# A change to a kernel

A Trainium2 kernel in Tile. Each change is traced through the code before it is run; then its result is given, and at the end why.

## The kernel

This version passes the check below. Parts that the changes do not touch are left out, as marked.

~~~python
import math
from contextlib import ExitStack
import concourse.bass as bass
import concourse.tile as tile
from concourse import mybir
from concourse._compat import with_exitstack
from concourse.masks import make_identity
F32 = mybir.dt.float32
BF = mybir.dt.bfloat16
I32 = mybir.dt.int32
F16 = mybir.dt.float16
U8 = mybir.dt.uint8
# ... lines 13 to 17 left out
P = 128
EPS = 1e-5
ALPHA, MU = 0.01, 2.5
ZS = MU * (1.0 - ALPHA) * math.sqrt(2.0)
GC = (1.0 - ALPHA) / ZS
LIN = ALPHA / GC
SUP = 8
GRP = 4
WIN = 42
PARTS = (59, 59, 59, 59, 48, 37, 27, 20, 16, 7)
SENT_LAST = 2
BUFS = 3
SIGMA = 5.8
ROW = P + 1
# ... lines 32 to 35 left out
def gnn_kernel(
# ... lines 37 to 43 left out
    f_t: bass.AP,
# ... lines 45 to 48 left out
    b_f2: bass.AP,
# ... lines 50 to 54 left out
):
    nc = tc.nc
    N, D = x.shape
    R, E = f_t.shape
    NT = E // P
    assert D == P and E % P == 0
    NB = (N + P - 1) // P
# ... lines 62 to 66 left out
    sups = chunks(NT, SUP)
    NS = len(sups)
    PER = SUP // GRP
    NG = (NT + GRP - 1) // GRP
    eps_of, left = [], NS
    for n in PARTS:
        n = min(n, left)
        if n:
            eps_of.append((NS - left, n))
            left -= n
    if left:
        eps_of[-1] = (eps_of[-1][0], eps_of[-1][1] + left)
    EPOCHS = len(eps_of)
    CAP, ZMIN = [], []
    for a, n in eps_of:
        mean = n * SUP * P * P / N
        dev = SIGMA * math.sqrt(mean)
        CAP.append(math.ceil((mean + dev) / P) * P)
        ZMIN.append(max(0, math.floor((mean - dev) / ZP) * ZP) if len(ZMIN) < BUFS else 0)
    assert all(c <= CAP[k % BUFS] for k, c in enumerate(CAP)) and (EPOCHS - 1) // BUFS < GRP
    Q = [c // P for c in CAP]
    ROWS = 2 * max(Q)
    SPAN = [ROWS // q for q in Q]
    assert all(NB * c < 1 << 24 and c < BIG - 1 for c in CAP)
    const = ctx.enter_context(tc.tile_pool(name="const", bufs=1))
    dram = ctx.enter_context(tc.tile_pool(name="dram", bufs=1, space=bass.MemoryType.DRAM))
    h_dram = dram.tile([N + P, 3 * D], BF, name="h_dram")
    rel_dram = dram.tile([1, E], U8, name="rel_dram")
# ... lines 95 to 100 stand in the diff
    ones1 = const.tile([1, P], F32, name="ones1")
    pcol = const.tile([P, 1], F32, name="pcol")
    nc.gpsimd.iota(pcol, pattern=[[0, 1]], base=0, channel_multiplier=1,
                   allow_small_or_imprecise_dtypes=True)
    prow = const.tile([P, 1], F32, name="prow")
    late = const.tile([P, 1], F32, name="late")
    nrow = const.tile([P, 1], F32, name="nrow")
    pneg = const.tile([P, 1], F32, name="pneg")
    def rows_in_thirds():
        nc.vector.tensor_scalar(prow, pcol, float(WIN), -float(WIN), op0=ALU.is_ge, op1=ALU.mult)
        nc.vector.tensor_add(prow, prow, pcol)
        nc.vector.tensor_scalar(late, pcol, float(2 * WIN), -float(WIN), op0=ALU.is_ge, op1=ALU.mult)
        nc.vector.tensor_add(prow, prow, late)
        nc.vector.tensor_scalar(nrow, prow, -1.0, None, op0=ALU.mult)
    irow = const.tile([P, P], F32, name="irow")
    nc.gpsimd.iota(irow, pattern=[[1, P]], base=0, channel_multiplier=0,
                   allow_small_or_imprecise_dtypes=True)
    make_identity(nc, ident)
# ... lines 119 to 123 left out
    def early_constants():
# ... lines 125 to 127 left out
        nc.vector.tensor_scalar(lift, ident, BIG, None, op0=ALU.mult)
        nc.vector.scalar_tensor_tensor(tri, irow, pcol, lift, op0=ALU.is_gt, op1=ALU.add)
        nc.vector.tensor_sub(rest_h, ones_h, tri)
        nc.vector.tensor_scalar(pneg, pcol, -1.0, None, op0=ALU.mult)
# ... lines 132 to 138 left out
    EARLY = eps_of[-SENT_LAST][0]
    kept_tile = EARLY * SUP
    ix_kept = const.tile([P, NT - kept_tile], I32, name="ix_kept")
    kept_rows = dram.tile([P, NT - kept_tile, ROW], F32, name="kept_rows")
    hi_f = const.tile([P, NT], F32, name="hi_f")
    lo_w = const.tile([P, NT + NT % 2], BF, name="lo_b")
    lo_b = lo_w[:, 0:NT]
    w_sb = const.tile([P, NT], F32, name="w_sb")
    base_i = const.tile([1, NG], I32, name="base_i")
    agg = const.tile([P, NB * P], F32, name="agg")
    w_in = const.tile([P, P], F32, name="w_in")
    w_f1 = const.tile([P, P], F32, name="w_f1")
    w_f2 = const.tile([P, P], F32, name="w_f2")
    b2 = const.tile([P, 1], F32, name="b2")
    b1 = const.tile([P, 1], F32, name="b1")
    bz = const.tile([P, 1], F32, name="bz")
    mark = const.tile([P, GRP], F32, name="mark")
# ... lines 156 to 161 stand in the diff
    def clear(k, c, engine):
        b, n = cleans[c]
        if b == NB - 1:
            m = CAP[k] * ROW // ZP
            rows = bufs[k][b * CAP[k]:(b + 1) * CAP[k], :].rearrange("(p s) r -> p (s r)", p=ZP)
            for o, w in chunks(m, zero.shape[1]):
                engine.dma_start(rows[:, o:o + w], zero[:, :w])
            return None
        m = (CAP[k] - ZMIN[k]) * ROW // ZP
        rows = bufs[k][b * CAP[k]:(b + n) * CAP[k], :].rearrange("(b c) r -> b c r", c=CAP[k])[:, ZMIN[k]:, :]
        return engine.dma_start(rows.rearrange("b (p s) r -> p b (s r)", p=ZP),
                                zero[:, :n * m].rearrange("p (b m) -> p b m", b=n))
    HEAD = 4
    BY = 50
    x_sb = agg.rearrange("p (b d) -> p b d", d=D)
# ... lines 177 to 186 left out
    def scaled_means(a, b):
        nc.vector.reciprocal(rstd[:, a:b], rstd[:, a:b])
        nc.vector.scalar_tensor_tensor(down[:, a:b], mv[:, a:b, 0], -1.0, rstd[:, a:b], op0=ALU.mult, op1=ALU.mult)
    def rows_of_h(b, n, xn, xt, left, hs, psum):
        def normed():
            for j in range(n):
                nc.scalar.activation(xn[:, j], x_sb[:, b + j, :], AF.Identity, scale=rstd[:, b + j:b + j + 1],
                                     bias=down[:, b + j:b + j + 1])
        def turned():
            pt = kept[0] = psum("pt")
            for j in range(n):
                nc.tensor.transpose(pt[:, j, :], xn[:, j], ident)
        def cut():
            nc.scalar.activation(xt[:, :n], kept[0][:, :n], AF.Relu)
        def product():
            ph = kept[0] = psum("ph")
            for j in range(n):
                nc.tensor.matmul(ph[:, j, :], xt[:, j, :], w_in, start=True, stop=True)
# ... lines 205 to 207 left out
        def first_copy():
            nc.scalar.activation(hs[:, :n, 0, :], kept[0][:, :n], AF.Copy)
        def first_rest():
            nc.vector.tensor_sub(left[:, :n], kept[0][:, :n], hs[:, :n, 0, :])
        def other_parts():
            nc.scalar.activation(hs[:, :n, 1, :], left[:, :n], AF.Copy)
            nc.vector.tensor_sub(hs[:, :n, 2, :], left[:, :n], hs[:, :n, 1, :])
# ... lines 215 to 217 left out
        return [normed, turned, cut, product, first_part, other_parts, first_copy, first_rest]
    whole = (NB - 1) // GRP * GRP
    units = [(b, n, P) for b, n in chunks(whole - GRP, GRP)]
    units += [(whole - GRP, GRP // 2, P), (whole - GRP // 2, GRP // 2, P)]
    units += [(whole + b, n, P) for b, n in chunks(NB - 1 - whole, GRP)] + [(NB - 1, 1, LASTB)]
# ... lines 223 to 234 left out
    def half(unit, po, ge):
        w = width(unit)
        nc.tensor.matmul(po[:, :w], w_o1, agg[:, unit[0] * P:unit[0] * P + w], start=True, stop=True)
        nc.scalar.activation(ge[:, :w], po[:, :w], AF.Gelu, scale=ZS / LIN, bias=bz)
    def bent(unit, po, ge, sm):
        w = width(unit)
        nc.vector.tensor_add(sm[:, :w], po[:, :w], ge[:, :w])
    def rest(unit, sm, py):
        b, n, rows = unit
        for j in range(n):
            nc.tensor.matmul(py[:rows, j, :], sm[:, j * P:j * P + rows], w_o2, start=True, stop=True)
# ... lines 246 to 252 left out
    with tc.tile_pool(name="ld", bufs=4) as ld, \
            tc.tile_pool(name="edge", bufs=2) as edge, \
            tc.tile_pool(name="cnt", bufs=3) as cnt, \
            tc.tile_pool(name="msg", bufs=6) as msg, \
            tc.tile_pool(name="row", bufs=4) as rowp, \
            tc.tile_pool(name="ps1", bufs=1, space=PSUM) as ps1, \
# ... lines 259 to 261 left out
        NF = 3
        fbufs = [ld.tile([P, SUP * P], F32, name=f"f{i}", bufs=1) for i in range(NF)]
        def fill(i, engine):
            engine.memset(fbufs[i], 1.0)
        FEW = 10 * SUP
        def parts_tile():
            return edge.tile([P, GRP, 3, D], BF, name="hs")
        early = (eps_of[0][1] + 3) * PER
        banks = ["pg0", "pg1"]
        pu_names = ["pu"]
        def bank(name):
            banks.append(banks.pop(0))
            return ps1.tile([P, GRP, P], F32, name=banks[-1])
# ... lines 275 to 281 left out
        def head_of(c):
# ... lines 283 to 301 left out
            def spread():
                pb = kept[0] = bank("pb")
                flat = pb.rearrange("p j e -> p (j e)")[:, :m * GRP].rearrange("p (s t) -> p s t", t=GRP)
                nc.tensor.matmul(flat, ones1, base_f[:, :m].unsqueeze(2).to_broadcast([1, m, GRP]),
# ... lines 306 to 308 left out
            def turned():
                pd = kept[0] = bank("pd")
                for j, (o, w) in enumerate(cells):
                    nc.tensor.transpose(pd[:w, j, :], rel[:, o:o + w], ident)
            def written():
                w = cells[-1][1]
                whole = len(cells) - (w < P)
                if whole:
                    nc.scalar.activation(rb[:, :whole], kept[0][:, :whole], AF.Copy)
                    nc.sync.dma_start(rel_dram[0, a * P:(a + whole * P) * P].rearrange("(c t e) -> t c e", t=P, e=P),
                                      rb[:, :whole])
                if w < P:
                    nc.scalar.activation(rb[:w, whole], kept[0][:w, whole], AF.Copy)
                    nc.sync.dma_start(rel_dram[0, (a + whole * P) * P:(a + n) * P].rearrange("(t e) -> t e", e=P),
                                      rb[:w, whole])
# ... lines 324 to 326 left out
            def bounded():
                most = edge.tile([1, 1], F32, name="most")
                nc.vector.tensor_reduce(most, base_f[:, :early], op=ALU.max, axis=AX.X)
                nc.vector.tensor_scalar(bad[0:1, 2:3], most, float(HEAD * P - WIN), None, op0=ALU.is_gt)
                nc.vector.tensor_scalar(base_i[:, :early], base_f[:, :early], float(HEAD * P - WIN), None, op0=ALU.min)
            def binned():
                whole_bins(hi_f[:, a + z:a + n], sf[:, z:], si[:, z:])
            def placed():
                nc.vector.scalar_tensor_tensor(lo_b[:, a + z:a + n], hi_f[:, a + z:a + n], -float(P), sf[:, z:],
                                               op0=ALU.mult, op1=ALU.add)
# ... lines 337 to 339 left out
        ds = edge.tile([P, FEW], I32, name="ds", bufs=1)
        ss = edge.tile([P, FEW], I32, name="ss", bufs=1)
        dsf = edge.tile([P, FEW], F32, name="dsf", bufs=1)
        ssf = edge.tile([P, FEW], F32, name="ssf", bufs=1)
        h_first = const.tile([P, 1, 3, D], BF, name="h_first")
# ... lines 345 to 349 left out
        nc.gpsimd.memset(w_f1, 0.0)
        fill(0, nc.vector)
        early_constants()
        nc.sync.dma_start(fbufs[0][0:R, :], f_t[:, 0:SUP * P])
        nc.sync.dma_start(w_f1[0:R, :], w_f1_t)
        nc.sync.dma_start(w_f1[R:R + 1, :], b_f1)
        nc.sync.dma_start(w_f2, w_f2_t)
        nc.sync.dma_start(b2, b_f2.rearrange("o p -> p o"))
        nc.sync.dma_start(w_sb[:, 0:FEW], w_col[:, 0:FEW])
        spare = const.tile([P, 2], F32, name="spare")
        nc.scalar.activation(spare[:, 0:1], eps, AF.Sqrt)
        nc.scalar.activation(irow_ps, irow, AF.Copy)
        nc.gpsimd.memset(zero, 0.0)
        clear(0, len(cleans) - 1, nc.gpsimd)
        nc.gpsimd.dma_start(h_dram[NB * P:N + P, :], zero[:N + P - NB * P, 0:3 * D // 2].bitcast(BF))
        fill(1, nc.gpsimd)
        def later_fills():
            for t in [fbufs[i] for i in range(2, NF)] + [x_sb[:, NB - 1, :]]:
                nc.vector.memset(t[:, 0:2], 0.0)
            for i in range(2, NF):
                fill(i, nc.gpsimd)
            nc.gpsimd.memset(x_sb[:, NB - 1, :], 0.0)
        def more_loads():
            load(1)
            one["fetched"]()
            nc.sync.dma_start(w_sb[:, FEW:CH], w_col[:, FEW:CH])
        def late_loads():
            nc.sync.dma_start(w_sb[:, CH:NT], w_col[:, CH:NT])
# ... lines 378 to 383 left out
        groups = [(t0 + a, g) for t0, nt in sups for a, g in chunks(nt, GRP)]
        flow, rest_of = [], list(range(EARLY, NS))
        start, gap = eps_of[1][0], (eps_of[5][0] - eps_of[1][0]) // (NS - EARLY)
        for s in range(EARLY):
            flow.append(s)
            if s >= start and (s - start) % gap == gap - 1 and rest_of:
                flow.append(rest_of.pop(0))
        flow += rest_of
        place_of = {s: i for i, s in enumerate(flow)}
        seq = [s * PER + i for s in flow for i in range(PER) if s * PER + i < NG]
        def at(p):
            return seq[p] if p < len(seq) else NG
        def sup_at(p):
            return flow[p] if p < len(flow) else NS
        epoch = [k for k, (a, n) in enumerate(eps_of) for _ in range(n)]
        first = {a * PER: k for k, (a, n) in enumerate(eps_of)}
        loaded, onehot, bins_of, slots, hidden, taken = {}, {}, {}, {}, {}, {}
        def load(s):
            if s >= NS:
# ... lines 403 to 408 stand in the diff
            loaded[s] = (fb,)
            if s > 2:
                targets(s)
        def targets(s):
            t0, nt = sups[s]
            e0, n = t0 * P, nt * P
            rb = ld.tile([P, SUP * P], U8, name="rbc")
            nc.sync.dma_start(rb[:, :n], rel_dram[:, e0:e0 + n].to_broadcast([P, n]))
            loaded[s] += (rb,)
            if s < FEW // SUP:
                loaded[s] += (h_first.rearrange("p b k d -> p (b k d)"),)
            else:
                window(s)
        def window(s):
            hw = ld.tile([P, PER, D], BF, name="hw")
            for i in range(PER):
                g = s * PER + i
                if g < NG:
                    at = nc.sync.value_load(base_i[0:1, g:g + 1], min_val=0, max_val=N)
                    nc.sync.dma_start(hw[:3 * WIN, i, :], h_dram[bass.ds(at, WIN), :].rearrange("r (k d) -> k r d", k=3))
            loaded[s] += (hw,)
        def pick_part(g):
            if g >= NG:
                return
            s, i = divmod(g, PER)
            if i == 0:
                onehot[s] = edge.tile([P, SUP * P], BF, name="oh", bufs=3)
            o, n = i * GRP * P, groups[g][1] * P
            oh = onehot[s][:, o:o + n]
            nc.scalar.activation(oh, loaded[s][1][:, o:o + n], AF.Abs, bias=pneg if s < FEW // SUP else nrow)
            nc.scalar.activation(oh, oh, AF.Relu, scale=-1.0, bias=onesb[:, 0:1])
        last = {}
        begins = {}
        def s_of(g):
            return g // PER
        def tiles_of(k):
            g = eps_of[k][0] * PER
            return sum(groups[i][1] for i in range(g, min(g + eps_of[k][1] * PER, NG)))
        def bins(g):
            if g >= NG:
                return
            t, n = groups[g]
            kept = s_of(g) >= EARLY
            so = cnt.tile([P, GRP, NB], F16, name="so_kept" if kept else "so", bufs=2 if kept else 3)
            if g in first:
                k = first[g]
                m = FEW if g == 0 else tiles_of(k)
                if s_of(g) < EARLY:
                    begins[k] = (t, cnt.tile([P, max(n for _, n in eps_of) * SUP], F32, name="hic", bufs=2))
                else:
                    begins[k] = (t, cnt.tile([P, eps_of[k][1] * SUP], F32, name=f"hic{k}", bufs=1))
                nc.vector.tensor_scalar(begins[k][1][:, :m], hi_f[:, t:t + m], float(CAP[k]), -BIG, op0=ALU.mult, op1=ALU.add)
                last[k] = none
            k = epoch[s_of(g)]
            before = last[k]
            for j in range(n):
                nc.vector.scalar_tensor_tensor(so[:, j], irow_ps[:, :NB], hi_f[:, t + j:t + j + 1],
                                               so[:, j - 1] if j else before, op0=ALU.is_equal, op1=ALU.add)
# ... lines 467 to 469 left out
        def count(g):
            if g >= NG:
                return
            n = groups[g][1]
            before, so = bins_of.pop(g)
# ... lines 475 to 480 left out
            if g + 1 == BY:
                pt = ps1.tile([P, GRP * P], F32, name="ph")[:, :NB]
                nc.tensor.matmul(pt, ones_h, so[:, n - 1], start=True, stop=True)
                mm = cnt.tile([P, 2], F32, name="mm")
                nc.vector.tensor_reduce(mm[:, 0:1], pt[:, :NB - 1], op=ALU.max, axis=AX.X)
                nc.vector.tensor_scalar(bad[:, 3:4], mm[:, 0:1], float(ZMIN[0]), None, op0=ALU.is_gt)
            if g + 1 in first or g + 1 == NG:
                k = epoch[g // PER]
                pt = ps1.tile([P, GRP, P], F32, name="ph")[:, 0, :NB]
                nc.tensor.matmul(pt, ones_h, so[:, n - 1], start=True, stop=True)
                mm = cnt.tile([P, 2], F32, name="mm")
                nc.vector.tensor_reduce(mm[:, 0:1], pt, op=ALU.max, axis=AX.X)
                nc.vector.tensor_reduce(mm[:, 1:2], pt[:, :NB - 1], op=ALU.min, axis=AX.X)
                i = 4 + 2 * k
                nc.vector.tensor_scalar(bad[:, i:i + 1], mm[:, 0:1], float(CAP[k]), None, op0=ALU.is_gt)
                nc.vector.tensor_scalar(bad[:, i + 1:i + 2], mm[:, 1:2], float(ZMIN[k]), None, op0=ALU.is_lt)
        def read(g):
            if g >= NG:
                return
            n = groups[g][1]
            sl = cnt.tile([P, GRP], F32, name="sl")
            pc = counts.pop(g)
            nc.vector.tensor_reduce(sl[:, :n], pc[:, :n], op=ALU.max, axis=AX.X)
            slots[g] = sl
        def number(g):
            if g >= NG:
                return
            (t, n), k = groups[g], epoch[g // PER]
            t0, hic = begins[k]
            if s_of(g) < EARLY:
                ix = cnt.tile([P, GRP], I32, name="ix", bufs=8)
            else:
                ix = ix_kept[:, t - kept_tile:t - kept_tile + n]
            nc.vector.scalar_tensor_tensor(ix[:, :n], slots.pop(g)[:, :n], BIG + CAP[k] - 1, hic[:, t - t0:t - t0 + n],
# ... lines 515 to 520 stand in the diff
            n = groups[g][1] * P
# ... lines 522 to 528 stand in the diff
                return
            n = groups[g][1] * P
            ge = edge.tile([P, GRP * P], F32, name="ge")
            nc.scalar.activation(ge[:, :n], units_of[g][:, :n], AF.Gelu, scale=ZS)
# ... lines 533 to 538 stand in the diff
            nc.vector.scalar_tensor_tensor(sm[:, :n], units_of.pop(g)[:, :n], LIN, hidden[g][:, :n],
                                           op0=ALU.mult, op1=ALU.add)
            hidden[g] = sm
        rows_of = {}
        def gather(g):
            if g >= NG:
                return
            n = groups[g][1] * P
# ... lines 547 to 552 stand in the diff
            else:
                nc.tensor.matmul(ph[:, :n], hw[:3 * WIN, g % PER, :], oh[:3 * WIN, o:o + n], start=True, stop=True)
            rows_of[g] = ph
        def take(g):
            if g >= NG:
# ... lines 558 to 563 stand in the diff
        def weigh(g):
            if g >= NG:
# ... lines 566 to 583 stand in the diff
            for j in range(n):
                if s_of(g) < EARLY:
                    nc.tensor.transpose(pt[:, j, :], mt[:, j * P:(j + 1) * P], ident)
                else:
# ... lines 588 to 607 stand in the diff
                scatter_tile(g, ms, ix, j)
        def scatter_tile(g, ms, ix, j):
                k = epoch[g // PER]
                i = nc.gpsimd.indirect_dma_start(
                    out=bufs[k][:, :], out_offset=bass.IndirectOffsetOnAxis(ap=ix[:, j:j + 1], axis=0),
                    in_=ms[:, j, :], in_offset=None)
                apart(i, f"slots{k}", f"slots{k}")
                if g < BY:
                    apart(i, "cleared", "filled")
        def apart(i, others, own):
            tc.declare_no_dep(i.ins, group=others, reason="slots are disjoint")
            tc.add_to_no_dep_group(own, i.ins)
        rows_in, sel, pgs = {}, {}, {}
        order_of = []
        for k in range(EPOCHS):
            cs = list(range(-(-NB // SPAN[k])))
            order_of.append(cs if k < EPOCHS - 1 else cs[-1:] + cs[:-1])
# ... lines 625 to 627 left out
        def fetch(k, c):
# ... lines 629 to 632 left out
            rw = rowp.tile([P, ROWS, ROW], F32, name="rw")
            nc.sync.dma_start(rw[:, :n * Q[k]].rearrange("p (b q) r -> p b (q r)", b=n),
                              bufs[k][b * CAP[k]:(b + n) * CAP[k], :].rearrange("(b p q) r -> p b (q r)", b=n, p=P))
            rows_in[c] = rw
        def choose(k, c):
# ... lines 638 to 641 left out
            se = rowp.tile([P, ROWS, P], F32, name="se", bufs=2)
            own = marks[:, k // BUFS * P:(k // BUFS + 1) * P]
            first = k == EPOCHS - 1 and c == order_of[k][1]
            for a, n in chunks(m, GRP if first else m):
                nc.vector.tensor_tensor(se[:, a:a + n], own.unsqueeze(1).to_broadcast([P, n, P]),
                                        rows_in[c][:, a:a + n, P:P + 1].to_broadcast([P, n, P]), op=ALU.is_equal)
            sel[c] = se
        def add(k, b, q):
            g = b % GRP
            c, i = b // SPAN[k], b % SPAN[k]
            if q == 0 and g == 0:
                pgs[0] = bank("pg") if pu_names == ["pu"] else ps1.tile([P, GRP, P], F32, name="pg0")
# ... lines 654 to 660 left out
            if i == SPAN[k] - 1 or b == NB - 1:
                rows_in.pop(c), sel.pop(c)
                fetch(k, behind(k, c, AHEAD))
            if g == GRP - 1 or b == NB - 1:
# ... lines 665 to 670 left out
                if k == EPOCHS - SENT_LAST - 1:
                    plain.append(dst)
# ... lines 673 to 675 left out
        def fold():
            dst = plain.pop(0)
            w = dst.shape[1]
            po = ps1.tile([P, GRP * P], F32, name=("pu", "ph")[len(folded) % 2])
            nc.tensor.matmul(po[:, :w], w_o1, dst, start=True, stop=True)
            nc.scalar.activation(dst, po[:, :w], AF.Copy)
            folded.append(w)
# ... lines 683 to 707 left out
        def few_places():
            nc.vector.scalar_tensor_tensor(lo_b[:, 0:FEW], hi_f[:, 0:FEW], -float(P), ssf, op0=ALU.mult, op1=ALU.add)
        def other_starts():
            m = tiles_of(0)
            nc.vector.tensor_scalar(begins[0][1][:, FEW:m], hi_f[:, FEW:m], float(CAP[0]), -BIG, op0=ALU.mult, op1=ALU.add)
        def spread_tiles(g, pb, a, n):
            for j in range(a, a + n):
                t = g * GRP + j
                nc.tensor.transpose(pb[:, j, :], dsf[:, t:t + 1].to_broadcast([P, P]), ident)
        def pick_group(g, pb):
            pick_tiles(g, pb, 0, GRP)
# ... lines 719 to 724 left out
        onehot[0] = edge.tile([P, SUP * P], BF, name="oh", bufs=3)
        loaded[0] = (fbufs[0], None, h_first.rearrange("p b k d -> p (b k d)"))
        pu, pw, ph, pt = [ps1.tile([P, GRP * P], F32, name=name) for name in ("pu", "pw", "ph", "pt")]
        ge, hg = [edge.tile([P, GRP * P], F32, name=name) for name in ("ge", "hg")]
        sm, mt = [edge.tile([P, GRP * P], F32, name=name, bufs=3) for name in ("sm", "mt")]
        ms = msg.tile([P, GRP, ROW], F32, name="ms")
# ... lines 731 to 790 left out
        nc.scalar.activation(w_f2, w_f2, AF.Copy, scale=GC)
# ... lines 792 to 841 left out
        def output_bias():
            for m in range(1, GRP):
                nc.vector.tensor_scalar(marks[:, m * P:(m + 1) * P], irow, float(m * P), None, op0=ALU.add)
                nc.vector.memset(mark[:, m:m + 1], float(m * P))
            nc.vector.tensor_scalar(w_o1, w_o1, LIN, None, op0=ALU.mult)
            nc.vector.tensor_scalar(w_o2, w_o2, GC, None, op0=ALU.mult)
            nc.vector.tensor_scalar(bz, b1, ZS, None, op0=ALU.mult)
            nc.vector.tensor_scalar(lift, onesb, b1, LIN, op0=ALU.mult, op1=ALU.mult)
            pb1 = bank("pb1")[:, 0, :]
            nc.tensor.matmul(pb1, lift, w_o2, start=True, stop=True)
            nc.vector.tensor_add(bo2, bo2, pb1)
        def named(make, names):
            box = {}
            def run(name, begin):
                if begin:
                    box.update(make())
                box[name]()
            return [lambda name=name, i=i: run(name, i == 0) for i, name in enumerate(names)]
# ... lines 860 to 865 left out
        def rows_unit(b, n):
            rw = rowp.tile([P, ROWS, ROW], F32, name="rw")
            four = [rw[:, j * GRP:(j + 1) * GRP, 0:P] for j in range(3)]
            return dict(enumerate(rows_of_h(b, n, *four, parts_tile(), bank)))
        PIECE = 12
        loads = [lambda a=a, n=n: old_piece(HEAD + a, n) for a, n in chunks(NB - HEAD, PIECE)]
        single = [lambda b=b: stats(edge, b) for b in range(HEAD, NB)]
        steps = [one["placed"], loads.pop(0), one["limits"]]
# ... lines 874 to 876 left out
        steps.append(heads_of[0].pop(0))
        for c in range(1, NC):
            if loads:
                steps.append(loads.pop(0))
            if c + 1 < NC:
                steps.append(heads_of[c].pop(0))
            for f in heads_of[c - 1]:
                steps.append(f)
                if c > 1:
                    steps.append(single.pop(0))
        steps += loads + [late_loads, later_loads, last_loads]
        for i in range(0, len(single), 2):
            steps.append(lambda two=single[i:i + 2]: [f() for f in two])
        steps.append(lambda: deviations(HEAD, NB))
# ... lines 891 to 894 left out
        steps.append(output_bias)
        COUNT = len(steps)
        taken_steps = slot = 0
        def step():
            nonlocal taken_steps, slot, apart_by
            if opening:
                apart_by += 1
                if apart_by % 2 == 0:
                    opening.pop(0)()
                return
            slot += 1
            while taken_steps < COUNT and taken_steps * 3 * (eps_of[0][1] * PER - 22) < slot * COUNT:
# ... lines 907 to 909 left out
        def chores(g):
            nonlocal cleared, at_first, work, done, lo, hi, summing, spill, begun
            k = epoch[g // PER]
            g0, ng = eps_of[k][0] * PER, min(eps_of[k][1] * PER, NG - eps_of[k][0] * PER)
# ... lines 914 to 932 left out
                return k
            begins_at, chosen_at, sums_at = times(k)
            if spill and i < begins_at:
                lo = done
                hi = begun + -(-spill * (i + 1) // begins_at)
            if i == begins_at:
                assert done == len(work)
                summing = k - 1
                work = [(b, q) for b in range(NB) for q in range(Q[k - 1])]
                lo = hi = done = 0
                begin(k - 1)
            if i == chosen_at:
                choose(k - 1, 0)
            if i >= sums_at:
                upto = len(work) - (LEFT if k == EPOCHS - 1 else spilled(k - 1))
# ... lines 948 to 953 stand in the diff
            g = seq[p]
            s = g // PER
            if p == (FEW // SUP - 3) * PER:
                assert not opening
            if p % PER == 0:
                load(sup_at(p // PER + 3))
            if s < EARLY:
# ... lines 961 to 969 stand in the diff
            number(at(p + 1))
            weigh(at(p + 1))
            if p <= AHEAD_FROM:
                gather(at(p + 1))
                take(at(p + 1))
            parts(lo + (hi - lo) // 2)
            mix(at(p + 1))
            if p >= AHEAD_FROM:
                gather(at(p + 2))
                take(at(p + 2))
            if p == 0:
                turn(at(1))
                send(at(1))
            if p >= SOON:
                step()
            if p <= AHEAD_FROM:
                hide(at(p + 2))
                bend(at(p + 2))
            else:
                hide(at(p + 3))
                bend(at(p + 3))
            if p < SOON:
                step()
            count(at(p + 2))
            if p <= AHEAD_FROM:
                smooth(at(p + 2))
            if 0 < p < SOON:
                turn(at(p + 1))
                send(at(p + 1))
                if p == 1:
                    pick_part(at(3))
            if p == AHEAD_FROM:
                assert taken_steps == COUNT
                pu_names[:] = ["pg1", "pu"]
                hide(at(p + 3))
                bend(at(p + 3))
            pick_part(at(p + 3 - (p == 0)))
            bins(at(p + 3))
            read(at(p + 2))
# ... lines 1009 to 1016 stand in the diff
            for n in range(2 * NF):
                yield fbufs[n // 2][:, n % 2 * GRP * P:(n % 2 + 1) * GRP * P]
            for t in (w_sb, hi_f):
                for o in range(0, NT // (GRP * P) * (GRP * P), GRP * P):
                    yield t[:, o:o + GRP * P]
            for o in range(0, NT // 2 // (GRP * P) * (GRP * P), GRP * P):
                yield lo_w.bitcast(F32)[:, o:o + GRP * P]
            for name in ("hg", "mt", "sm", "hg", "mt", "sm"):
                yield edge.tile([P, GRP * P], F32, name=name, **({"bufs": 3} if name != "hg" else {}))
        places = homes()
        rows_got = []
        def old(n):
            if n < len(wanted):
                xr = next(places).rearrange("p (b d) -> p b d", b=GRP)
                old_rows(wanted[n], xr, nc.sync)
                rows_got.append((wanted[n], xr))
# ... lines 1033 to 1036 left out
        def refill(g):
            if g < NG:
                t, n = groups[g]
                back[g] = msg.tile([P, GRP, ROW], F32, name="ms")
                nc.sync.dma_start(back[g][:, :n, :], kept_rows[:, t - kept_tile:t - kept_tile + n, :])
# ... lines 1042 to 1045 left out
        nc.vector.tensor_scalar(bad[:, 1:2], ends[:, 1:2], float(WIN - 1), None, op0=ALU.is_gt)
# ... lines 1047 to 1052 left out
        g1 = EARLY * PER
        for g in range(g1, g1 + 4):
            refill(g)
        for g in range(g1, NG):
            refill(g + 4)
            k = chores(g)
            scatter(g, back.pop(g))
# ... lines 1060 to 1066 left out
        assert Q[k] == 1 and ROWS >= 3 * GRP
        thirds = {"rw": {}, "se": {}}
        own = marks[:, k // BUFS * P:(k // BUFS + 1) * P]
        latest = {}
        def third(name, i, shape):
            if i % 3 == 0:
                latest[name] = rowp.tile(shape, F32, name=name, **({"bufs": 2} if name == "se" else {}))
            return latest[name][:, i % 3 * GRP:i % 3 * GRP + units[i][1]]
        def fetch_unit(i):
            if i < len(units):
                b, n, _ = units[i]
                rw = thirds["rw"][i] = third("rw", i, [P, ROWS, ROW])
                nc.sync.dma_start(rw, bufs[k][b * CAP[k]:(b + n) * CAP[k], :].rearrange("(b p) r -> p b r", p=P))
        def choose_unit(i):
            if i < len(units):
                n, rw = units[i][1], thirds["rw"][i]
                se = thirds["se"][i] = third("se", i, [P, ROWS, P])
                nc.vector.tensor_tensor(se, own.unsqueeze(1).to_broadcast([P, n, P]),
                                        rw[:, :, P:P + 1].to_broadcast([P, n, P]), op=ALU.is_equal)
        def part_of(unit):
            return agg[:, unit[0] * P:unit[0] * P + width(unit)]
        def summed_up(i):
            n, rw, se = units[i][1], thirds["rw"].pop(i), thirds["se"].pop(i)
            pg = ps1.tile([P, GRP, P], F32, name=("pg0", "pg1")[i % 2])
            for j in range(n):
                nc.tensor.matmul(pg[:, j, :], rw[:, j, 0:P], se[:, j, :], start=True, stop=True)
            nc.vector.tensor_add(part_of(units[i]), part_of(units[i]), pg.rearrange("p b n -> p (b n)")[:, :width(units[i])])
        bent_of, out_of = {}, {}
        def bend_unit(i):
            w = width(units[i])
            ge = edge.tile([P, GRP * P], F32, name="ge")
            nc.scalar.activation(ge[:, :w], part_of(units[i]), AF.Gelu, scale=ZS / LIN, bias=bz)
            sm = bent_of[i] = edge.tile([P, SUP * P], BF, name="oh", bufs=3).bitcast(F32)
            engine = nc.gpsimd if units[i][1] == GRP else nc.vector
            engine.tensor_add(sm[:, :w], part_of(units[i]), ge[:, :w])
        def rest_unit(i):
            if 0 <= i < len(units):
                out_of[i] = ps1.tile([P, GRP, P], F32, name=("pu", "ph", "pw", "pt")[i % 4])
                rest(units[i], bent_of.pop(i), out_of[i])
        def store_unit(i):
            if not 0 <= i < len(units):
                return
            py, (was, xr), unit = out_of.pop(i), rows_got.pop(0), units[i]
            assert was == unit
            ys = msg.tile([P, GRP, ROW], F32, name="ms")[:, :, 0:P]
            if i % 3 == 1 and i < len(units) - 8:
                b, n, rows = unit
                nc.scalar.activation(ys, py, AF.Copy)
# ... lines 1115 to 1138 left out
    with tc.If(flag > 0):
        with tc.tile_pool(name="gl", bufs=1) as gl, tc.tile_pool(name="gps", bufs=1, space=PSUM) as gps:
# ... lines 1141 to 1148 left out
            before = gl.tile([P, P], F32, name="before")
            nc.vector.tensor_scalar(before, irow, pcol, None, op0=ALU.is_lt)
            fb = gl.tile([R + 1, P], F32, name="gfb")
            nc.vector.memset(fb, 1.0)
            with tc.For_i(0, NT, 1) as t:
# ... lines 1154 to 1164 left out
                hg = gl.tile([P, D], F32, name="ghg")
# ... lines 1166 to 1179 left out
                pu = gps.tile([P, P], F32, name="gpu")
                nc.tensor.matmul(pu, w_f1[:R + 1, :], fb, start=True, stop=True)
                ge = gl.tile([P, P], F32, name="gge")
                nc.scalar.activation(ge, pu, AF.Gelu, scale=ZS)
                sm = gl.tile([P, P], F32, name="gsm")
                nc.vector.scalar_tensor_tensor(sm, pu, LIN, ge, op0=ALU.mult, op1=ALU.add)
                pw = gps.tile([P, P], F32, name="gpw")
                nc.tensor.matmul(pw, ones1[:, :P], b2row, start=True, stop=False)
                nc.tensor.matmul(pw, sm, w_f2, start=False, stop=True)
                ms = gl.tile([P, P], F32, name="gms")
# ... lines 1190 to 1202 left out
            for b, n in chunks(NB, GRP):
                pt = gps.tile([P, GRP * P], F32, name="gpt")
                w = min(N, (b + n) * P) - b * P
                for j in range(n):
                    rows = min(P, N - (b + j) * P)
                    at = gl.tile([P, P], F32, name="gat")
# ... lines 1209 to 1211 left out
        with tc.tile_pool(name="gfin", bufs=1) as fin, tc.tile_pool(name="gfps", bufs=1, space=PSUM) as fps:
            for unit in units:
                xr, ys = fin.tile([P, GRP, P], F32, name="xr"), fin.tile([P, GRP, P], F32, name="ys")
                ge, sm = fin.tile([P, GRP * P], F32, name="fge"), fin.tile([P, GRP * P], F32, name="fsm")
# ... lines 1216 to 1247 left out
def kernel(**inputs):
# ... lines 1249 to 1252 left out
    args = [nc.dram_tensor(k, v.shape, mybir.dt.from_np(v.dtype), kind="ExternalInput").ap()
            for k, v in arrays.items()]
    args.append(nc.dram_tensor("out_0", arrays["in_x"].shape, F32, kind="ExternalOutput").ap())
# ... lines 1256 to 1259 left out
~~~

## The check

Each version is built for the chip and then run in the instruction-level simulator with its race detector on. The run must end, and the outputs must be finite and agree with the reference within bounds. A version can fail by a data race, a semaphore race, a deadlock, NaN or inf, wrong values, a read of memory that it has not written, or a refusal by the build. The simulator fills memory that was never written with NaN and refuses most reads of bytes that still belong to an earlier tile. Tile gives a tile its slot at its first write; tiles of one tag take their slots in the order in which the code first writes them, while other ready work may be reordered; a deadlock over slots is found when the kernel is built.

## Change 1, to the kernel above

~~~diff
--- before.py
+++ after.py
@@ -95,6 +95,11 @@
     stores = [dram.tile([NB * CAP[k], ROW], F32, name=f"buf{k}") for k in range(min(BUFS, EPOCHS))]
     bufs = [stores[k % BUFS][0:NB * CAP[k], :] for k in range(EPOCHS)]
     tab = dram.tile([N + P, D], F32, name="tab")
+    NEWS = 20
+    BATCH = 6
+    RD = R * (NS - NEWS)
+    w_parts = dram.tile([2 * 3 * (R + 1), P], BF, name="w_parts")
+    f_parts = dram.tile([3 * RD, SUP * P], BF, name="f_parts")
     ident = const.tile([P, P], F32, name="ident")
     eps = const.tile([P, 1], F32, name="eps")
     nc.vector.memset(eps, EPS)
@@ -156,6 +161,8 @@
     w_o1 = const.tile([P, P], F32, name="w_o1")
     w_o2 = const.tile([P, P], F32, name="w_o2")
     bo2 = const.tile([P, P], F32, name="bo2")
+    w1s = const.tile([P, P], BF, name="w1s")
+    wls = const.tile([P, P], BF, name="wls")
     CB = 2
     zero = const.tile([ZP, CB * max(c - z for c, z in zip(CAP[:BUFS], ZMIN)) * ROW // ZP], F32, name="zero")
     cleans = [(b, n) for b, n in chunks(NB - 1, CB)] + [(NB - 1, 1)]
@@ -403,6 +410,20 @@
                 return
             t0, nt = sups[s]
             e0, n = t0 * P, nt * P
+            if place_of[s] >= NEWS:
+                i = place_of[s] - NEWS
+                whole = fbufs[(NEWS + i // 2) % NF].bitcast(BF)
+                if i % 2 == 0 and i < 2 * NF:
+                    nc.vector.memset(whole[96:P, :], 1.0)
+                fb = whole[:, i % 2 * SUP * P:(i % 2 + 1) * SUP * P]
+                cut = f_parts.rearrange("(k r) e -> k r e", k=3)
+                o = 0
+                for m in (3, 2, 1):
+                    nc.sync.dma_start(fb[o:o + m * R, :n], cut[0:m, i * R:(i + 1) * R, :n])
+                    o += m * R
+                loaded[s] = (fb,)
+                targets(s)
+                return
             fb = fbufs[place_of[s] % NF]
             if s > 0:
                 nc.sync.dma_start(fb[0:R, :n], f_t[:, e0:e0 + n])
@@ -515,6 +536,10 @@
                                            op0=ALU.min, op1=ALU.add)
             taken[g] = ix
         units_of = {}
+        def new(g):
+            return place_of[s_of(g)] >= NEWS
+        def by_edge(g):
+            return new(g) and s_of(g) < EARLY
         def hide(g):
             if g >= NG:
                 return
@@ -522,7 +547,7 @@
             o = g % PER * GRP * P
             pu = ps1.tile([P, GRP * P], F32, name=pu_names[0])
             pu_names.append(pu_names.pop(0))
-            nc.tensor.matmul(pu[:, :n], w_f1, loaded[g // PER][0][:, o:o + n], start=True, stop=True)
+            nc.tensor.matmul(pu[:, :n], w1s if new(g) else w_f1, loaded[g // PER][0][:, o:o + n], start=True, stop=True)
             units_of[g] = pu
         def bend(g):
             if g >= NG:
@@ -533,6 +558,9 @@
             hidden[g] = ge
         def smooth(g):
             if g >= NG:
+                return
+            if new(g):
+                units_of.pop(g)
                 return
             n = groups[g][1] * P
             sm = edge.tile([P, GRP * P], F32, name="sm", bufs=3)
@@ -547,6 +575,13 @@
             o = g % PER * GRP * P
             oh, hw = onehot[g // PER], loaded[g // PER][2]
             ph = ps1.tile([P, GRP * P], F32, name="ph")
+            if by_edge(g):
+                for j in range(groups[g][1]):
+                    a = o + j * P
+                    nc.tensor.matmul(ph[:, j * P:(j + 1) * P], oh[:3 * WIN, a:a + P], hw[:3 * WIN, g % PER, :],
+                                     start=True, stop=True)
+                rows_of[g] = ph
+                return
             if g // PER < FEW // SUP:
                 for q in range(3):
                     nc.tensor.matmul(ph[:, :n], hw[:, q * D:(q + 1) * D], oh[:, o:o + n], start=(q == 0), stop=(q == 2))
@@ -558,6 +593,13 @@
                 return
             n = groups[g][1] * P
             hg = edge.tile([P, GRP * P], F32, name="hg")
+            if by_edge(g):
+                t = groups[g][0]
+                for j in range(groups[g][1]):
+                    nc.scalar.activation(hg[:, j * P:(j + 1) * P], rows_of[g][:, j * P:(j + 1) * P], AF.Copy,
+                                         scale=w_sb[:, t + j:t + j + 1])
+                rows_of[g] = hg
+                return
             nc.scalar.activation(hg[:, :n], rows_of[g][:, :n], AF.Copy)
             rows_of[g] = hg
         pws = {}
@@ -566,18 +608,43 @@
                 return
             n = groups[g][1] * P
             pw = ps1.tile([P, GRP * P], F32, name="pw")
-            nc.tensor.matmul(pw[:, :n], w_f2, hidden.pop(g)[:, :n], start=True, stop=True)
             pws[g] = pw
+            if not new(g):
+                nc.tensor.matmul(pw[:, :n], w_f2, hidden.pop(g)[:, :n], start=True, stop=True)
+                return
+            ge, fb, o = hidden.pop(g), loaded[g // PER][0], g % PER * GRP * P
+            if not by_edge(g):
+                nc.tensor.matmul(pw[:, :n], w_f2, ge[:, :n], start=True, stop=False)
+                nc.tensor.matmul(pw[:, :n], wls, fb[:, o:o + n], start=False, stop=True)
+                return
+            for a in range(0, n, P):
+                nc.tensor.matmul(pw[:, a:a + P], ge[:, a:a + P], w_f2, start=True, stop=False)
+                nc.tensor.matmul(pw[:, a:a + P], fb[:, o + a:o + a + P], wls, start=False, stop=True)
         mixed = {}
         def mix(g):
             if g >= NG:
                 return
             n = groups[g][1] * P
+            if by_edge(g):
+                t, n = groups[g]
+                ms = msg.tile([P, GRP, ROW], F32, name="ms")
+                pw, hg = pws.pop(g), rows_of.pop(g)
+                nc.vector.tensor_tensor(ms[:, :n, 0:P], pw.rearrange("p (j f) -> p j f", f=P)[:, :n],
+                                        hg.rearrange("p (j f) -> p j f", f=P)[:, :n], op=ALU.mult)
+                places_in(g, ms)
+                mixed[g] = ms
+                return
             mt = edge.tile([P, GRP * P], F32, name="mt", bufs=3)
+            if new(g):
+                nc.vector.tensor_tensor(mt[:, :n], pws.pop(g)[:, :n], rows_of.pop(g)[:, :n], op=ALU.mult)
+                mixed[g] = mt
+                return
             nc.vector.scalar_tensor_tensor(mt[:, :n], pws.pop(g)[:, :n], b2, rows_of.pop(g)[:, :n],
                                            op0=ALU.add, op1=ALU.mult)
             mixed[g] = mt
         def turn(g):
+            if by_edge(g):
+                return
             n = groups[g][1]
             pt = ps1.tile([P, GRP, P], F32, name="pt")
             mt = mixed.pop(g)
@@ -588,20 +655,26 @@
                     nc.tensor.matmul(pt[:, j, :], mt[:, j * P:(j + 1) * P], w_o1, start=True, stop=True)
             mixed[g] = pt
         def send(g):
+            if by_edge(g):
+                scatter(g, mixed.pop(g))
+                return
             t, n = groups[g]
             ms = msg.tile([P, GRP, ROW], F32, name="ms")
+            places_in(g, ms)
+            pt = mixed.pop(g)
+            for j in range(n):
+                nc.scalar.activation(ms[:, j, 0:P], pt[:, j], AF.Copy, scale=w_sb[:, t + j:t + j + 1])
+            if s_of(g) >= EARLY:
+                nc.scalar.dma_start(kept_rows[:, t - kept_tile:t - kept_tile + n, :], ms[:, :n, :])
+                return
+            scatter(g, ms)
+        def places_in(g, ms):
+            t, n = groups[g]
             m = epoch[s_of(g)] // BUFS
             if m:
                 nc.scalar.activation(ms[:, :n, P], lo_b[:, t:t + n], AF.Identity, bias=mark[:, m:m + 1])
             else:
                 nc.scalar.activation(ms[:, :n, P], lo_b[:, t:t + n], AF.Copy)
-            pt = mixed.pop(g)
-            for j in range(n):
-                nc.scalar.activation(ms[:, j, 0:P], pt[:, j], AF.Copy, scale=w_sb[:, t + j:t + j + 1])
-            if s_of(g) >= EARLY:
-                nc.scalar.dma_start(kept_rows[:, t - kept_tile:t - kept_tile + n, :], ms[:, :n, :])
-                return
-            scatter(g, ms)
         def scatter(g, ms):
             ix = taken.pop(g)
             for j in range(groups[g][1]):
@@ -948,6 +1021,95 @@
                 lo = upto * (i - sums_at) // (ng - sums_at)
                 hi = upto * (i + 1 - sums_at) // (ng - sums_at)
             return k
+        def stacked_weights():
+            W = rowp.tile([P, ROWS, P], F32, name="se", bufs=2).rearrange("p q r -> p (q r)")
+            w1t, lin, r = [W[:, i * P:(i + 1) * P] for i in range(3)]
+            three = [W[:, (3 + 2 * i) * P:(3 + 2 * i) * P + 3 * P // 2].bitcast(BF).rearrange("p (k f) -> p k f", k=3)
+                     for i in range(2)]
+            b2r, unit_row = W[0:1, 7 * P:8 * P], W[0:1, 8 * P:9 * P]
+            got = [None]
+            few_rows = 32
+            views = [w_parts[i * 3 * (R + 1):(i + 1) * 3 * (R + 1), :].rearrange("(k r) f -> k r f", k=3) for i in range(2)]
+            def rows_of_one():
+                nc.sync.dma_start(b2r, b_f2)
+                nc.vector.tensor_scalar(unit_row, irow[0:1, :], float(R), None, op0=ALU.is_equal)
+                nc.vector.memset(w1s, 0.0)
+                nc.vector.memset(wls, 0.0)
+            def flipped():
+                ps = got[0] = bank("pb")
+                nc.tensor.transpose(ps[:, 0, :], w_f1, ident)
+                nc.scalar.activation(w1t, ps[:, 0, :], AF.Copy, scale=LIN)
+            def joined():
+                ps = bank("pb")
+                nc.tensor.matmul(ps[:, 0, :], w1t, w_f2, start=True, stop=False)
+                nc.tensor.matmul(ps[:, 0, :], unit_row, b2r, start=False, stop=True)
+                nc.scalar.activation(lin, ps[:, 0, :], AF.Copy)
+            def first_cut(i):
+                of = (w_f1, lin)[i][:few_rows]
+                nc.scalar.activation(three[i][:few_rows, 0, :], of, AF.Copy)
+                nc.vector.tensor_sub(r[:few_rows], of, three[i][:few_rows, 0, :])
+            def second_cut(i):
+                nc.scalar.activation(three[i][:few_rows, 1, :], r[:few_rows], AF.Copy)
+                nc.vector.tensor_sub(three[i][:few_rows, 2, :], r[:few_rows], three[i][:few_rows, 1, :])
+                nc.sync.dma_start(views[i].rearrange("k r f -> r k f"), three[i][:R + 1])
+            def back_in(i):
+                to, o = (w1s, wls)[i], 0
+                for k in (0, 0, 0, 1, 1, 2):
+                    nc.sync.dma_start(to[o:o + R, :], views[i][k, 0:R, :])
+                    o += R
+                nc.sync.dma_start(to[o:o + 3, :], views[i][:, R, :])
+            return [rows_of_one, flipped, joined] + [lambda f=f, i=i: f(i) for i in range(2)
+                                                     for f in (first_cut, second_cut, back_in)]
+        def splitting(b, h, early_one):
+            at0 = NEWS + b * BATCH
+            mine = flow[at0:at0 + BATCH]
+            runs = []
+            for i, s in enumerate(mine):
+                n = sups[s][1] * P
+                if runs and runs[-1][1] + runs[-1][2] == s and n == SUP * P:
+                    runs[-1][2] += 1
+                else:
+                    runs.append([i, s, 1, n])
+            HALF = SUP * P // 2
+            m = R * len(mine)
+            box = {}
+            def asked():
+                if early_one:
+                    W = rowp.tile([P, ROWS, P], F32, name="se", bufs=2).rearrange("p q r -> p (q r)")
+                    box["f"], flat = W[:, 0:HALF], W[:, HALF:HALF + 3 * HALF // 2].bitcast(BF)
+                else:
+                    box["f"] = edge.tile([P, GRP * P], F32, name="sm", bufs=3)
+                    flat = parts_tile().rearrange("p n k d -> p (n k d)")
+                box["p"] = flat.rearrange("p (k e) -> p k e", k=3)
+                for i, s, c, n in runs:
+                    w = min(HALF, max(0, n - h * HALF))
+                    if w < HALF:
+                        nc.sync.dma_start(box["f"][i * R:(i + c) * R, w:], f_t[:, :HALF - w])
+                    if w:
+                        e = s * SUP * P
+                        of = f_t[:, e:e + c * n].rearrange("f (s e) -> s f e", s=c)
+                        nc.sync.dma_start(box["f"][i * R:(i + c) * R, :w], of[:, :, h * HALF:h * HALF + w])
+            def high():
+                nc.scalar.activation(box["p"][:m, 0, :], box["f"][:m], AF.Copy)
+            def left():
+                nc.vector.tensor_sub(box["f"][:m], box["f"][:m], box["p"][:m, 0, :])
+            def middle():
+                nc.scalar.activation(box["p"][:m, 1, :], box["f"][:m], AF.Copy)
+            def low():
+                nc.vector.tensor_sub(box["p"][:m, 2, :], box["f"][:m], box["p"][:m, 1, :])
+            def kept_away():
+                r0 = b * BATCH * R
+                nc.sync.dma_start(f_parts.rearrange("(k r) e -> r k e", k=3)[r0:r0 + m, :, h * HALF:(h + 1) * HALF],
+                                  box["p"][:m])
+            return [asked, high, left, middle, low, kept_away]
+        todo = {}
+        for b in range(-(-(NS - NEWS) // BATCH)):
+            for h in range(2):
+                start_at = 2 * (NEWS + b * BATCH - 3) - 16 + 6 * h
+                for i, f in enumerate(splitting(b, h, start_at < eps_of[1][0] * PER - 4)):
+                    todo.setdefault(start_at + (0, 2, 2, 3, 3, 4)[i], []).append(f)
+        for i, f in enumerate(stacked_weights()):
+            todo.setdefault(12 + i, []).append(f)
         k = 0
         SOON, SLACK, AHEAD_FROM = 10, 40, eps_of[1][0] * PER
         for p in range(len(seq)):
@@ -961,9 +1123,17 @@
                 k = chores(g)
             else:
                 lo = hi = done
-            if p > SOON and p != SLACK:
-                turn(at(p - (p > SLACK)))
-                send(at(p - (p > SLACK)))
+            if SOON < p < SLACK:
+                turn(at(p))
+                send(at(p))
+            if p >= SLACK:
+                if by_edge(g):
+                    send(g)
+                if p > SLACK and not by_edge(at(p - 1)):
+                    turn(at(p - 1))
+                    send(at(p - 1))
+            for f in todo.pop(p, []):
+                f()
             if p > AHEAD_FROM:
                 smooth(at(p + 2))
             step()
@@ -1009,8 +1179,7 @@
             parts(hi)
             step()
             assert k == 0 or taken_steps == COUNT
-        turn(seq[-1])
-        send(seq[-1])
+        assert not todo and by_edge(seq[-1])
         pu_names[:] = ["pu"]
         wanted = units
         def homes():
~~~

### Trace

1. The hunks, in order.
   - DRAM tiles `w_parts` and `f_parts`, with `NEWS` = 20 and `BATCH` = 6.
   - SBUF tiles `w1s` and `wls`, BF, 256 bytes per partition each.
   - `load`: for places ≥ 20, two BF halves in each `fbufs` tile.
   - `hide`, `smooth`, `gather`, `take`, `weigh`, `mix`, `turn`, `send`: new branches touching `pu`, `ph`, `pw`, `hg`, `ge`, `ms`.
   - `places_in` is split out of `send`.
   - `stacked_weights`, `splitting` and `todo` use tags `se`, `sm`, `hs` and banks `pg0`/`pg1`.
   - The loop's turn/send schedule and the final assert change.

2. Rows of the stack. The loads use m = 3, 2, 1, so 6R rows. `back_in` puts weight parts 0,0,0,1,1,2 at the same offsets, then three bias rows at 6R. R = 20 (`f_t` is the transposed `edge_attr_20`), so 6R = 120; `memset(whole[96:P, :], 1.0)` comes before the loads, which write rows 96–119 over it, and `few_rows` = 32 covers R + 1 = 21 rows. Pairing: f0,f1,f2 with w0; f0,f1 with w1; f0 with w2. The dropped terms are of third order. Rows 120–122 carry the ones for the bias; rows 123–127 are ones in `fb` and zero in `w1s`/`wls` by their memsets.

3. The algebra. `w1t` = LIN·w_f1ᵀ, so `w1t.T @ w_f2` = LIN·w_f1·w_f2, and `unit_row` adds `b_f2` in row R. The old value was w_f2ᵀ(LIN·pu + ge) + b2; the new one is the same sum. By edge, `ge.T @ w_f2 + fb.T @ wls` gives [edge, feature], and `gather` gives `oh.T @ hw`, also [edge, feature]. `w_sb` as a per-partition scale is then per edge. `w_f2` is scaled by GC before the loop, so `joined` reads the scaled one. This agrees.

4. PSUM flags. In `weigh` by edge, each 128-column piece opens with start and closes before the next start. The PSUM page of the Trainium skill says that `first_mm` clears bits over the bank and not data; closed pieces keep their sums. An fp32 matmul followed by a bf16 one accumulates fp32 output; each instruction has a matching pair of dtypes.

5. `fbufs` reuse. Place 20 uses tile (20)%3 = 2, last held by place 17. Its load comes at p = 34, while groups 34 and 35 had `hide` at p = 32 and 33. Place 22 uses tile 0 (place 18, last hide at p = 35) and is loaded at p = 38. Place 24 uses tile 1 (place 19) at p = 42. Memsets occur at i = 0, 2, 4, each before both halves' readers. Place 26 overwrites place 20's half at p = 46; group 41's `weigh` was at p = 40. Ordering of WAR is tracked on these tiles.

6. Are `f_parts` written before they are read? `start_at` = 18 + 12b + 6h, and `kept_away` comes 4 later, so half 1 is stored at p = 28 + 12b. The first load of the batch is at 34 + 12b. If PARTS sums to NS = 391, there are 62 batches; the last has 5 members, stores at p = 760, and len(seq) is near 782. Rows end at 371R = RD. A short last super-tile is filled by `f_t[:, :HALF - w]`, so no column stays unwritten. The source [c, R, w] against destination [c·R, w] has the same form as the `hw` load, 3×42 rows into 126.

7. Schedule of send. p = 39 turns 39; `mix(at(40))` was emitted at p = 39; p = 40 sends 40. Kept groups are turned at p−1 under `p > SLACK`. The final assert: start = 59, gap = (284−59)//23 = 9, so the 23 kept supers enter by s near 265, long before EARLY = 368. `flow` ends on an early super. `todo` keys lie between 12 and 760, all popped.

8. Does `ge` with two buffers deadlock, now that it lives until `weigh`? For p < 118, `weigh(p+1)` precedes `bend(p+2)`: two live at most. At p = 118, ge of 119 is read first, then 120 and 121 are written: two. After it, `weigh(p+1)` frees one before `bend(p+3)`. It holds. `pu` is read only by Gelu for new groups, which shortens its life.

9. Tag `se`, two slots. W is written from p = 12 and last read by the DMA at p = 19. The first split tile is written at p = 18 and stored at 22; the next starts at 24. The last one under `start_at < 114` starts at 108 and stores at 112, before any `choose` of epoch 1. Needed width is 1280 floats; ROWS ≥ 12 by the assert gives at least 1536.

10. Tags `sm` and `hs` from start 114. `smooth` no longer takes `sm` for new groups, so splitting has it alone. `hs` is also the tag of the tile of `rows_unit`. Could a third `hs` be needed while the split one still has unemitted readers? The split tile is live for two trips, with three `step()` calls each, and one rows unit is six steps. At most one new unit seems to start its `hs` there. Lines 891 to 894 are left out, so this cannot be closed completely.

11. Banks. `flipped` and `joined` take `bank("pb")` at p = 13 and 14, each reading at once. A step's tile held in the other bank must be read between them; three `step()` calls fall between. The opening list is left out. The printed chains read a bank in their next function.

12. Earlier reads. `take` reads `w_sb` one or two positions sooner, and `places_in` reads `lo_b` one sooner. `late_loads` and `placed` sit in steps whose margin is partly unseen; `hi_f`, written beside `lo_b`, was already read three positions ahead by `bins`. `mark` is written before p = 118, and epoch 3 comes later. `w1s` is filled by p = 17, and first read at p = 38; `wls` by p = 20, and read at p = 39.

13. Operands. Every new vector or scalar op reads SBUF or one PSUM tensor; `mix` multiplies PSUM `pw` by SBUF `hg`. The memset starts at partition 96 with 32 rows. `ms` is first written in `mix`, then by `places_in`, then scattered one trip later, with six slots. Space grows by 512 bytes per partition; the total cannot be formed.

14. Weighing. No certain fault was found. The riskiest new accesses are the shared banks and `hs` slots, closed in the main by reads that follow immediately and by the `- 4` threshold; for data, `f_parts` is stored at 28 + 12b against a load at 34 + 12b. The forecast is a pass, with a slot deadlock as the leading alternative.

Verdict before the run: it passes the check (chance of passing: 77 in 100).

### Result

The version passed the check. It also gave the right result on a Trainium2 chip.

## Why change 1 passed

A near version read memory that it had not written, or went out of bounds:

~~~text
RuntimeError: Attempt to read data for sbuf tensor sm_41503 (id: 4962) accessed memory that's potentially conflicting with
  - sm_40153 (line 1081, id: 4804)
~~~

From that version to this one:

~~~diff
--- before.py
+++ after.py
@@ -1084,8 +1084,10 @@
                 for i, s, c, n in runs:
                     w = min(HALF, max(0, n - h * HALF))
+                    if w < HALF:
+                        nc.sync.dma_start(box["f"][i * R:(i + c) * R, w:], f_t[:, :HALF - w])
                     if w:
-                        of = f_t[:, s * SUP * P + h * HALF:s * SUP * P + h * HALF + (c - 1) * SUP * P + w]
-                        for j in range(c):
-                            nc.sync.dma_start(box["f"][(i + j) * R:(i + j + 1) * R, :w], of[:, j * SUP * P:j * SUP * P + w])
+                        e = s * SUP * P
+                        of = f_t[:, e:e + c * n].rearrange("f (s e) -> s f e", s=c)
+                        nc.sync.dma_start(box["f"][i * R:(i + c) * R, :w], of[:, :, h * HALF:h * HALF + w])
             def high():
                 nc.scalar.activation(box["p"][:m, 0, :], box["f"][:m], AF.Copy)
~~~

The weak point is the split of a partial super-tile. `high`, `left` and the rest work on whole rows: `box["f"][:m]`, HALF = 512 columns. `asked` loads only `w = min(HALF, max(0, n - h * HALF))` columns for each run, so a short super leaves columns `w:` of its R rows unloaded.

Here `if w < HALF` first copies `f_t[:, :HALF - w]` there. The shapes match because a run joins only when `n == SUP * P`, so a short super has c = 1.

The near version lacks that copy. Its message names a read of `sm_41503` meeting bytes of `sm_40153`: a slot of tag `sm` reused with columns never overwritten. The reader is likely `high`, since the message names no instruction. The tag fits. With NS = 391 the last super has flow place 288, in batch 44, whose `start_at` is 546 for half 0 and 552 for half 1. Both are past the 114 threshold, so `sm` is used and not `se`.

The rule, from the check and the message, is that the simulator refuses most reads of a tile where its slot still holds an earlier tile's bytes. The filler values are harmless, because `load` takes only `:n`. The other differing lines only merge per-super DMAs into one. The near version on a chip: not run.

The trace in hindsight. The forecast was right. Step 6 decided it: it quotes the filling copy and closes the unwritten columns, though step 14 then ranks banks and `hs` slots as riskier.

Step 12 is false twice. "`take` reads `w_sb` one or two positions sooner": the old `send` read it for position q at trip q+1, the new `take` at q−1, and at q−2 from p = 118 on, so two or three sooner. "`places_in` reads `lo_b` one sooner": it now runs in `mix` at q−1, so two.

Step 10, "so splitting has it alone": `homes` also takes two `sm` tiles after the loop.

Steps 10, 11 and 12 leaned on left-out lines. The result settles their doubts about `hs` slots, banks and late loads for the simulator, and the chip result was right too.

To carry over. When a change loads part of a pooled tile and then computes on its full width, check the shortest piece: the check refuses most reads of columns not written in that tile first, even columns whose results are later ignored.
